# A change to a kernel

A Trainium2 kernel in raw Bass. Each change is traced through the code before it is run; then its result is given, and at the end why.

## The inputs

From the reference program:

~~~python
kernel_name = 'mk_gps_d2_gnn_r8_d6e15e'
~~~

The reference program's inputs, by name, type and shape:

~~~text
x: float32 [6250, 256]
src: int32 [200000]
dst: int32 [200000]
edge_type_8: int32 [200000]
L0_gnn_W: float32 [8, 256, 256]
L0_gnn_W_root: float32 [256, 256]
L0_gnn_bias: float32 [256]
L0_mix_Wqkv: float32 [256, 768]
L0_mix_Wproj: float32 [256, 256]
L0_mix_bproj: float32 [256]
L0_mix_ln_g: float32 [256]
L0_mix_ln_b: float32 [256]
L0_mix_Wg1: float32 [256, 64]
L0_mix_bg1: float32 [64]
L0_mix_Wg2: float32 [64, 256]
L0_mix_bg2: float32 [256]
L0_ffn_W_fx: float32 [256, 512]
L0_ffn_b_fx: float32 [512]
L0_ffn_W_x: float32 [256, 512]
L0_ffn_b_x: float32 [512]
L0_ffn_W_slice: float32 [64, 64]
L0_ffn_b_slice: float32 [64]
L0_ffn_W_q: float32 [64, 64]
L0_ffn_W_k: float32 [64, 64]
L0_ffn_W_v: float32 [64, 64]
L0_ffn_W_out: float32 [512, 256]
L0_ffn_b_out: float32 [256]
L0_ffn_temperature: float32 [1, 8, 1, 1]
L1_gnn_w_neigh: float32 [256, 256]
L1_gnn_w_self: float32 [256, 256]
L1_gnn_b_self: float32 [256]
L1_mix_Wqkv: float32 [1536, 256]
L1_mix_Wout: float32 [256, 512]
L1_mix_bout: float32 [256]
L1_ffn_router_w: float32 [8, 256]
L1_ffn_w1: float32 [8, 256, 256]
L1_ffn_b1: float32 [8, 256]
L1_ffn_w2: float32 [8, 256, 256]
L1_ffn_b2: float32 [8, 256]
~~~

## The kernel

This version passes the check below. Parts that the changes do not touch are left out, as marked.

~~~python
import concourse.bass as bass
from concourse import mybir
from contextlib import ExitStack
FP32 = mybir.dt.float32
BF16 = mybir.dt.bfloat16
I32 = mybir.dt.int32
U16 = mybir.dt.uint16
ALU = mybir.AluOpType
ACT = mybir.ActivationFunctionType
AX = mybir.AxisListType.X
P = 128
N = 6250
C = 256
KC = C // P
NT = -(-N // P)
# ... lines 16 to 18 left out
R = 8
ET = -(-E // P)
GRP = 4
G = -(-ET // GRP)
T = G * GRP
BPB = 4
NPR = -(-(G + NT - 1) // BPB) * BPB
# ... lines 26 to 31 left out
TB = -(-ET // P)
# ... lines 33 to 35 left out
PROWS = 80
SCAT = 20
# ... lines 38 to 46 stand in the diff
SPARE = NST - -(-2 * N // P)
REG = NE * CAPT + SPARE
OR = 6
def build(nc, x, src, dst, etype, gnn0_w, gnn0_root, gnn0_bias, mix_wqkv, mix_wq_t, mix_wproj, mix_bproj,
# ... lines 51 to 55 left out
    with ctx:
# ... lines 57 to 118 left out
        def sem(name):
            name = share.get(name, (name, 0))[0]
            if name not in sems:
                sems[name] = ctx.enter_context(nc.semaphore(name))
            return sems[name]
# ... lines 124 to 134 left out
        swt_d = dram("slice_weights_t", (NT, P, 512))
# ... lines 136 to 139 left out
        acc = sb("acc", [P, NT, C])
        idx_t = sb("idx_t", [P, TW], I32)
        dl_t = sb("dl_t", [P, (NPR + 4) * GRP])
# ... lines 143 to 154 left out
        ident = sb("ident", [P, P])
        identb = sb("identb", [P, P], BF16)
        iota = sb("iota", [P, P])
        ones = sb("ones", [P, P])
# ... lines 159 to 164 left out
        tri_b = sb("tri_b", [P, P], BF16)
        ones_b = sb("ones_b", [P, P], BF16)
# ... lines 167 to 170 left out
        bank = [ctx.enter_context(nc.psum_tensor(f"bank{i}", [P, 512], FP32)) for i in range(8)]
# ... lines 172 to 174 left out
            def take(self, cols, dt=FP32, parts=P):
                words_ = -(-cols // 2) if dt in (BF16, U16) else cols
                a = arena[0:parts, self.at:self.at + words_]
                self.at += words_
                assert self.at <= 30000, self.at
                return a if dt == FP32 else a.bitcast(dt)
        ar = Arena()
# ... lines 182 to 231 left out
        ar = Arena(sort_at)
# ... lines 233 to 235 left out
        ar = Arena()
# ... lines 237 to 263 left out
        after_norm0 = max(ar.at, 13400)
        ar = Arena(after_norm0)
        c_oh = [ar.take(GRP * P, BF16).rearrange("p (j n) -> p j n", j=GRP) for _ in range(CPT)]
        c_toh = [ar.take(GRP * R, BF16).rearrange("p (j n) -> p j n", j=GRP) for _ in range(CPT)]
        zerob = ar.take(512, BF16)
        ar = Arena(after_norm0)
# ... lines 270 to 275 stand in the diff
        oht = [ar.take(GRP * P, BF16) for _ in range(BPB)]
        wsel = [ar.take(GRP * 3 * R).rearrange("p (j k n) -> p j k n", j=GRP, k=3) for _ in range(2)]
# ... lines 278 to 280 left out
        ar = Arena(0)
# ... lines 282 to 290 left out
        ar = Arena(after_weights0)
# ... lines 292 to 306 left out
        ar = Arena()
# ... lines 308 to 342 left out
        f_sum = ar.take(4)
        f_rsum = ar.take(4)
# ... lines 345 to 351 stand in the diff
        a_veps = [ar.take(1) for _ in range(2)]
        a_rstd = [ar.take(1) for _ in range(2)]
# ... lines 354 to 358 left out
        a_sw = [ar.take(512) for _ in range(2)]
        a_swt = [ar.take(512) for _ in range(2)]
        after_a = ar.at
        ar = Arena(after_a)
# ... lines 363 to 366 left out
        ar = Arena()
# ... lines 368 to 371 left out
        w_rt = ar.take(KC * 8).rearrange("p (k n) -> p k n", k=KC)
# ... lines 373 to 378 left out
        kv_at = ar.at
        logits = ar.take(NT * 8).rearrange("p (t e) -> p t e", e=8)
        pick = [ar.take(NT * 8).rearrange("p (t e) -> p t e", e=8) for _ in range(2)]
# ... lines 382 to 389 stand in the diff
        r_nt = ar.take(8)
# ... lines 391 to 404 left out
        ar = Arena(kv_at)
# ... lines 406 to 419 left out
        ar = Arena(after_c)
        c_x3 = [ar.take(C) for _ in range(3)]
        c_x4t = [ar.take(C) for _ in range(2)]
# ... lines 423 to 427 left out
        ar = Arena(after_norm0)
# ... lines 429 to 434 left out
        x4 = [ar.take(C) for _ in range(XR)]
        ar = Arena(x4_at)
# ... lines 437 to 439 left out
        ar = Arena(after_c)
# ... lines 441 to 445 left out
        def upto(step, value):
            return sem(step), value + share.get(step, (step, 0))[1]
        def due(value):
            return not isinstance(value, int) or value > 0
        def alone(eng):
            eng.nop(nofuse=True)
        def node_tiles(eng):
            yield 0, 0, 0
            yield 1, 1, 0
            with eng.Fori(1, NT // 2) as i:
                yield 2 * i, 0, i
                yield 2 * i + 1, 1, i
            yield NT - 1, 0, NT // 2
# ... lines 459 to 464 left out
        def skewed(eng):
            none = (None, None, None)
# ... lines 467 to 472 left out
        def is_last(t):
            return isinstance(t, int) and t == NT - 1
        def rows_of(t):
            return LAST if is_last(t) else P
# ... lines 477 to 486 left out
        def tile(v, t):
            return v[t, :, :] if isinstance(t, int) else v[bass.ds(t, 1), :, :].rearrange("a p c -> (a p) c")
        def at(v, t):
            return v[:, t, :] if isinstance(t, int) else v[:, bass.ds(t, 1), :].rearrange("p a c -> p (a c)")
        def span(v, start, n):
            return v[:, start:start + n] if isinstance(start, int) else v[:, bass.ds(start, n)]
# ... lines 493 to 517 left out
        def staged(eng):
            def stages(u):
                return [(u - k, (u - k) % 2, (u - k) // 2) if 0 <= u - k < NT else (None, None, None) for k in range(3)]
            for u in range(4):
                yield stages(u)
            with eng.Fori(2, NT // 2) as i:
                yield [(2 * i, 0, i), (2 * i - 1, 1, i - 1), (2 * i - 2, 0, i - 1)]
                yield [(2 * i + 1, 1, i), (2 * i, 0, i), (2 * i - 1, 1, i - 1)]
            for u in range(NT - 1, NT + 2):
                yield stages(u)
# ... lines 528 to 533 stand in the diff
                yield w
        def load_indices(sp, pre, chunk, half):
            first = chunk * (RS * GRP)
            sp.dma_start(idx_s[:, RS * GRP * half:RS * GRP * (half + 1)], span(idx_t, first, RS * GRP)).then_inc(sem(f"{pre}_idx{half}"), 16)
# ... lines 538 to 556 left out
        def gather_rows(pool, pre, table):
            for i, n in chunks(pool):
                for h in range(n):
# ... lines 560 to 567 left out
                    for j in range(GRP):
                        k = GRP * h + j
                        at_ = C * (GRP * slot + j)
                        pool.indirect_dma_start(
                            out=ring[:, at_:at_ + C], out_offset=None, in_=table,
                            in_offset=bass.IndirectOffsetOnAxis(ap=idx_s[:, k:k + 1], axis=0),
# ... lines 574 to 577 left out
        def _(sp):
# ... lines 579 to 585 left out
            full = words[0:TB * P * P, :].rearrange("(b t e) o -> t b (e o)", t=P, e=P)
# ... lines 587 to 691 left out
            for i in expert_tiles(sp):
                at_ = windows(sp, i * SPB, SPB, tile_row, REG - 1)
# ... lines 694 to 706 left out
        def _(pool):
            pool.iota(iota_i, pattern=[[1, P]], base=0, channel_multiplier=0).then_inc(sem("iotas"), 1)
            pool.iota(col_i, pattern=[[0, 1]], base=0, channel_multiplier=1).then_inc(sem("iotas"), 1)
            pool.memset(ones[:, :], 1.0).then_inc(sem("const"), 1)
            pool.memset(mhalf[:, :], -0.5).then_inc(sem("const"), 1)
            pool.memset(e_pad, PAD_DST << 16).then_inc(sem("words_packed"), 1)
            pool.iota(pair_i, pattern=[[1, NPR + 4]], base=0, channel_multiplier=0).then_inc(sem("iotas"), 1)
            pool.memset(onesb, 1.0).then_inc(sem("table_pad"), 1)
            pool.memset(ones_b[:, :], 1.0).then_inc(sem("const"), 1)
# ... lines 716 to 724 left out
            with pool.If(unsorted > 0):
                pool.wait_ge(*upto("q_posi", 1))
                with pool.Fori(0, ECOLS // SCAT) as i:
                    pool.tensor_copy(q_islot, span(q_posi, i * SCAT, SCAT)).then_inc(sem("q_slots"), 1)
                    pool.tensor_copy(q_wslot, span(e_dst, i * SCAT, SCAT)).then_inc(sem("q_slots"), 1)
                    pool.wait_ge(*upto("q_slots", 2 * i + 2))
                    alone(pool)
                    for k in range(SCAT):
                        pool.indirect_dma_start(
                            out=words[0:E, :], out_offset=bass.IndirectOffsetOnAxis(ap=q_islot[:, k:k + 1], axis=0),
                            in_=q_wslot[:, k:k + 1], in_offset=None).then_inc(sem("q_scattered"), 16)
# ... lines 736 to 740 left out
            for t, s, n in node_tiles(pool):
# ... lines 742 to 746 left out
                pool.tensor_copy(at(acc, t), bias0_b).then_inc(sem("n0_init"), 1)
            pool.wait_ge(*upto("n0_gvar", 1))
            pool.tensor_tensor(grstd[:, :], grstd[:, :], mhalf[:, 0:1].broadcast_to([P, NT]), ALU.pow).then_inc(sem("n0_grstd"), 1)
# ... lines 750 to 753 left out
            gather_rows(pool, "g0", y_table)
            if phase_end(pool):
# ... lines 756 to 766 stand in the diff
            for t in range(NT):
                s = t % 2
                pool.wait_ge(*upto("f2_var", t + 1))
                pool.tensor_tensor(a_rstd[s], a_veps[s], mhalf[:, 0:1], ALU.pow).then_inc(sem("f2_rstd"), 1)
# ... lines 771 to 776 left out
            def scatter(t):
                if t % RB == 0:
                    pool.wait_ge(*upto("r_pos", t // RB + 1))
                r = rows_of(t)
# ... lines 781 to 797 stand in the diff
                for h in range(SPB):
                    pool.wait_ge(*upto("s_y", i * SPB + h + 1))
                    alone(pool)
# ... lines 801 to 804 left out
            for t in range(NT):
# ... lines 806 to 808 left out
                for k in range(2):
                    pool.indirect_dma_start(
                        out=o_y[t % OR][k][0:r, :], out_offset=None, in_=ys_d[:, :],
                        in_offset=bass.IndirectOffsetOnAxis(ap=posy[0:r, t, k:k + 1], axis=0)).then_inc(sem(f"o_in{t % OR}"), 16)
            phase_end(pool)
        @block.scalar
        def _(act):
            if phase_end(act):
                return
            for t, s, n in skewed(act):
                if s[0] is not None:
# ... lines 820 to 822 left out
                    for b_ in range(4):
                        act.wait_ge(*upto(f"n0_y_mm{b_}", t_ + 1))
                        act.activation(ysb[s_][:, 512 * b_:512 * b_ + 512], bank[b_][:, :], ACT.Copy).then_inc(sem("n0_y_act"), 1)
                if t[0] is not None:
# ... lines 827 to 832 left out
                    act.activation(xnt[s_], bank[4][:, 0:C], ACT.Copy).then_inc(sem("n0_xnt"), 1)
# ... lines 834 to 853 left out
            for i, m1, m2 in gather_bodies(act):
                groups = windows(act, i * BPB + BPB, BPB, grp, G - 1)
                for h in range(BPB):
# ... lines 857 to 859 left out
                    if m1 is not None and h == 1:
# ... lines 861 to 863 left out
                        act.activation(m_ek, bank[4][:, 0:C], ACT.Exp).then_inc(sem("m1_ek"), 1)
# ... lines 865 to 868 left out
                    if m1 is not None and h == 3:
# ... lines 870 to 872 left out
                        act.activation(hg, g_b, ACT.Gelu, scale=-1.0).then_inc(sem("m1_hg"), 1)
# ... lines 874 to 876 left out
                        act.activation(hgt, bank[4][0:64, C + 64:C + 64 + P], ACT.Copy).then_inc(sem("m1_hgt"), 1)
# ... lines 878 to 888 left out
                    if m2 is not None and h == 1:
# ... lines 890 to 893 left out
                        if not is_last(m2):
# ... lines 895 to 898 left out
                            load_queries(m2 + 1, LAST if isinstance(m2, int) and m2 == NT - 2 else P)
                    if m2 is not None and h == 2:
# ... lines 901 to 903 left out
                        act.activation(m_prt, bank[2][:, 0:C], ACT.Copy).then_inc(sem("m2_prt"), 1)
            act.wait_ge(*upto("m2_out", NT))
            act.dma_start(rows(xm_d, NT - 1), m_out).then_inc(sem("m2_st"), 16)
# ... lines 907 to 930 stand in the diff
                act.wait_ge(*upto("fs_max", j + 1))
                act.activation(f_s2[:, P * j:P * j + P], f_s[:, P * j:P * j + P], ACT.Exp, bias=f_max[:, j:j + 1],
                               scale=1.0, accum_out=f_sum[:, j:j + 1]).then_inc(sem("fs_exp"), 1)
            if phase_end(act):
                return
            for (t, s, n), (tb, sb_, nb), (t_, s_, n_) in stepped():
                if tb is not None:
                    act.wait_ge(*upto("f2_t", tb + 1))
                    if due(tb - 1):
                        act.wait_ge(*upto("f2_z_mm", tb - 1))
                        act.wait_ge(*upto(f"f2_xnt_out{sb_}", 16 * nb))
                    act.activation(a_xnt[sb_], bank[2][:, 0:C], ACT.Copy).then_inc(sem("f2_xnt"), 1)
                    act.wait_ge(*upto("f2_xnt", tb + 1))
                    act.dma_start(tile(xnt3_d, tb), a_xnt[sb_]).then_inc(sem(f"f2_xnt_out{sb_}"), 16)
                if t_ is not None:
# ... lines 946 to 948 left out
                    act.activation(k_z[s_], bank[3][:, 0:C], ACT.Copy).then_inc(sem("f2_z"), 1)
                if t is not None:
                    act.wait_ge(*upto("f2_x2", t + 1))
                    act.activation(acc[:, t, :], k_x2[s], ACT.Copy, scale=degm[:, t:t + 1]).then_inc(sem("f2_keep"), 1)
            for s in range(2):
# ... lines 954 to 962 stand in the diff
                            act.wait_ge(*upto("kv_ss", m1))
                        act.activation(k_sq[:, 0:512], bank[2][:, :], ACT.Square).then_inc(sem("kv_sqk"), 1)
                        act.wait_ge(*upto("kv_v_mm", m1 + 1))
                        act.activation(k_sq[:, 512:1024], bank[3][:, :], ACT.Square).then_inc(sem("kv_sqv"), 1)
                        if due(m1):
                            act.wait_ge(*upto("kv_dots_mm", m1))
                        act.activation(k_v, bank[3][:, :], ACT.Copy).then_inc(sem("kv_v"), 1)
# ... lines 970 to 981 left out
                    if m2 is not None and h == 2 and not is_last(m2):
                        act.wait_ge(*upto("kq_mm", m2 + 1))
                        alone(act)
# ... lines 985 to 991 stand in the diff
                        act.wait_ge(*upto("c_r_mm", t_ - 1))
                    act.activation(c_x4t[s_], bank[2][:, 0:C], ACT.Copy).then_inc(sem("c_x4t"), 1)
                if t is not None:
# ... lines 995 to 1005 stand in the diff
                act.wait_ge(*upto("s_h_mm", q + 1))
                if due(q - 2):
                    act.wait_ge(*upto("s_y_mm", q - 2))
                for f in range(KC):
                    bias = b1_c[:, bass.ds(ex, 1), f:f + 1].rearrange("p a k -> p (a k)")
                    act.activation(s_h[s][f], bank[2 + s][:, P * f:P * f + P], ACT.Gelu, bias=bias).then_inc(sem("s_h"), 1)
            act.wait_ge(*upto("w_moe_in", 64))
            for i in expert_tiles(act):
                ex = windows(act, i * SPB + 1, SPB + 1, tile_exp, NE - 1)
                for h in range(SPB):
# ... lines 1016 to 1019 left out
                    act.activation(s_w1[h % 3], own, ACT.Copy).then_inc(sem("s_w1"), 1)
# ... lines 1021 to 1025 left out
        def _(dve):
            step = [0]
            def chain(ins):
                step[0] += 1
                ins.then_inc(sem("dve_chain"), 1)
                dve.wait_ge(sem("dve_chain"), step[0])
# ... lines 1032 to 1154 left out
            def variance(pre, src_, st, mv_, ve, t, ready):
                dve.wait_ge(*upto(*ready))
                alone(dve)
                dve.bn_stats(st, src_).then_inc(sem(pre + "_st"), 1)
                dve.wait_ge(*upto(pre + "_st", t + 1))
                alone(dve)
                dve.bn_aggr(mv_, st).then_inc(sem(pre + "_ag"), 1)
                dve.wait_ge(*upto(pre + "_ag", t + 1))
                dve.tensor_scalar(ve, mv_[:, 1:2], EPS, None, ALU.add).then_inc(sem(pre + "_var"), 1)
            def one_hots(v, wide, values, g):
                return dve.tensor_tensor(v, iota[:, 0:wide].unsqueeze(1).broadcast_to([P, GRP, wide]),
                                         span(values, g * GRP, GRP).unsqueeze(2).broadcast_to([P, GRP, wide]), ALU.is_equal)
# ... lines 1167 to 1216 left out
            rest = cnt[:, :, :]
            for k in range(3):
                part = rc3[:, :, R * k:R * k + R]
                chain(dve.tensor_copy(part, rest))
                if k < 2:
                    chain(dve.tensor_copy(rc_part, part))
                    chain(dve.tensor_tensor(rc_rest, rest, rc_part, ALU.subtract))
                    rest = rc_rest
# ... lines 1225 to 1351 left out
            dve.tensor_copy(bx3, bx_c.unsqueeze(2).broadcast_to([P, 4, 3])).then_inc(sem("rtemp"), 1)
# ... lines 1353 to 1357 left out
            for k in range(KC):
                dve.tensor_tensor(heads(w_log[:, k, :]), heads(bank[k][:, :]), rtemp_b.unsqueeze(2).broadcast_to([P, 8, 64]), ALU.mult).then_inc(sem("w_log"), 1)
            chain(dve.tensor_tensor(b_log, bank[3][0:3, :], bslice8, ALU.add))
# ... lines 1361 to 1367 stand in the diff
                    if due(t_ - 1):
                        dve.wait_ge(*upto("f1_lg", t_ - 1))
                    dve.tensor_reduce(a_max[s_], heads(lg[:, :]), AX, ALU.max).then_inc(sem("f1_mx"), 1)
                    dve.wait_ge(*upto("f1_mx", t_ + 1))
# ... lines 1372 to 1389 stand in the diff
                    dve.wait_ge(*upto("f1_sm", t_ + 1))
                    dve.reciprocal(a_rsum[s_], a_sum[s_]).then_inc(sem("f1_rs"), 1)
                    dve.wait_ge(*upto("f1_rs", t_ + 1))
                    if due(t_ - 1):
                        dve.wait_ge(*upto("f1_swt_mm", t_ - 1))
                        dve.wait_ge(*upto("f1_u_mm", t_ - 1))
                    dve.tensor_tensor(heads(a_sw[s_]), heads(a_ex[s_]), a_rsum[s_].unsqueeze(2).broadcast_to([P, 8, 64]), ALU.mult).then_inc(sem("f1_sw"), 1)
            four = range(4)
            blk = lambda v, j: v[:, P * j:P * j + P]
            dve.wait_ge(*upto("f1_u_mm", NT))
# ... lines 1400 to 1434 left out
            for (t, s, n), (t_, s_, n_), _ in stepped():
                if t_ is not None:
# ... lines 1437 to 1439 left out
                    dve.tensor_scalar(a_xn[s_][:, 0:C], k_x2[s_], a_mv[s_][:, 0:1], a_rstd[s_], ALU.subtract, ALU.mult).then_inc(sem("f2_xn"), 1)
                if t is not None:
# ... lines 1442 to 1445 left out
                    dve.tensor_tensor(k_x2[s], acc[:, t, :], bank[s][:, 0:C], ALU.add).then_inc(sem("f2_x2"), 1)
# ... lines 1447 to 1458 stand in the diff
                chain(dve.tensor_scalar(kv_mean[:, k, :], kv_mean[:, k, :], 1.0 / 64, None, ALU.mult))
                dve.tensor_tensor(heads(w_kv1[:, k, :], 16), heads(w_kv1[:, k, :], 16),
                                  kv_mean[:, k, :].unsqueeze(2).broadcast_to([P, 16, 64]), ALU.subtract).then_inc(sem("w_kv"), 1)
            def keys_values(m, h, k):
# ... lines 1463 to 1493 left out
                if (h, k) == (3, 4):
# ... lines 1495 to 1501 left out
                    dve.tensor_tensor(heads(k_kn), heads(bank[2][:, :]), k_rs.unsqueeze(2).broadcast_to([P, 8, 64]), ALU.mult).then_inc(sem("kv_kn"), 1)
# ... lines 1503 to 1515 left out
            def add_own(m, h, added):
# ... lines 1517 to 1520 left out
                if h == 2:
                    dve.wait_ge(*upto("kq_mm", m + 1))
                    dve.wait_ge(*upto("g1_add", added))
                    dve.scalar_tensor_tensor(at(acc, m), bank[6][:, 0:C], col(degm, m), at(acc, m), ALU.mult, ALU.add).then_inc(sem("kq_add"), 1)
                    dve.wait_ge(*upto("kq_add", m + 1))
            for i, m1, m2 in gather_bodies(dve):
                ws = sum_windows(i)
# ... lines 1528 to 1534 stand in the diff
                    add_sum("g1", g - 1, ws[h], (h + 3) % BPB)
# ... lines 1536 to 1544 left out
            chain(dve.tensor_scalar(tri_b[:, :], iota[:, :], pcol[:, 0:1], None, ALU.is_gt))
            chain(dve.tensor_scalar(desc8, iota[:, 0:8], -1.0, 8.0, ALU.mult, ALU.add))
            chain(dve.tensor_scalar(base8, iota[:, 0:8], float(CAPT * P), None, ALU.mult))
            row8 = iota[:, 0:8]
            chain(dve.tensor_tensor(upto8, row8.unsqueeze(1).broadcast_to([P, 8, 8]), row8.unsqueeze(2).broadcast_to([P, 8, 8]), ALU.is_le))
# ... lines 1550 to 1561 stand in the diff
                    dve.wait_ge(*upto("r_exp", b_ + 1))
                    chain(dve.tensor_reduce(rb[1], ra[1], AX, ALU.add))
                    chain(dve.reciprocal(rb[1], rb[1]))
                    chain(dve.tensor_tensor(ra[0], ra[1], each(rb[1]), ALU.mult))
                if part in (2, 4):
                    k, probs = (0, ra[0]) if part == 2 else (1, ra[1])
                    chain(dve.tensor_reduce(rb[3 + k], probs, AX, ALU.max))
                    chain(dve.tensor_tensor(ra[2], probs, each(rb[3 + k]), ALU.is_ge))
                    chain(dve.tensor_tensor(ra[2], ra[2], desc, ALU.mult))
                if part in (3, 5):
                    k = 0 if part == 3 else 1
                    chain(dve.tensor_reduce(rb[2], ra[2], AX, ALU.max))
                    chain(dve.tensor_tensor(pick[k][:, sl, :], desc, each(rb[2]), ALU.is_equal))
# ... lines 1575 to 1590 stand in the diff
                        chain(dve.tensor_copy(pos[:, sl, k], posf[:, sl, k]))
                    chain(dve.tensor_tensor(rb[5], rb[3], rb[4], ALU.add))
                    chain(dve.tensor_scalar(rb[5], rb[5], 1e-12, None, ALU.max))
# ... lines 1594 to 1606 stand in the diff
                if tb is not None:
                    dve.wait_ge(*upto("c_x3", tb + 1))
                    dve.bn_stats(c_stats[sb_], c_x3[tb % 3]).then_inc(sem("c_st"), 1)
                    dve.wait_ge(*upto("c_st", tb + 1))
# ... lines 1611 to 1623 stand in the diff
            dve.wait_ge(*upto("r_count_mm", 1))
            chain(dve.tensor_tensor(zero_row[:, :], bank[5][0:1, 0:8], base8[0:1, :], ALU.add))
# ... lines 1626 to 1638 left out
            dve.tensor_tensor(tile_row[:, :], r_row, iota[0:1, 0:NST], ALU.add).then_inc(sem("r_tiles"), 1)
# ... lines 1640 to 1677 left out
        def _(pe):
            mm = pe.matmul
            def transposes(dst_, src_, n_=KC):
                for k in range(n_):
                    last = pe.transpose(dst_[:, P * k:P * k + P], src_[:, P * k:P * k + P], ident[:, :])
                return last
# ... lines 1684 to 1892 left out
            mm(bank[2][:, 0:8], ones[0:1, :], rtemp_r, start=True, stop=True).then_inc(sem("wl_mm"), 1)
            for j in range(4):
# ... lines 1895 to 1907 stand in the diff
                    pe.wait_ge(*upto("f1_xnt", t + 1))
# ... lines 1909 to 1926 stand in the diff
                for j in range(4):
                    last = pe.transpose(bank[k][:, P * j:P * j + P], f_u[:, j, P * k:P * k + P], ident[:, :])
# ... lines 1929 to 1962 left out
            for (t, s, n), (tb, sb_, nb), (t_, s_, n_) in stepped():
# ... lines 1964 to 1971 left out
                if tb is not None:
                    pe.wait_ge(*upto("f2_xn", tb + 1))
# ... lines 1974 to 2033 left out
            for i, m1, m2 in gather_bodies(pe):
                groups = windows(pe, i * BPB, BPB, grp, G - 1)
                for h in range(BPB):
                    g = i * BPB + h
                    pe.wait_ge(*upto("g1_oh", g + 1))
# ... lines 2039 to 2046 left out
                return
            def ranks(b_):
# ... lines 2049 to 2078 stand in the diff
                return
            def rows_in(q, h, back):
# ... lines 2081 to 2150 left out
~~~

## The check

Each version is built for the chip and then run in the instruction-level simulator with its race detector on. The run must end, and the outputs must be finite and agree with the reference within bounds. A version can fail by a data race, a semaphore race, a deadlock, NaN or inf, wrong values, a read of memory that it has not written, or a refusal by the build. The simulator fills memory that was never written with NaN and refuses most reads of bytes that still belong to an earlier tile.

## Change 1, to the kernel above

~~~diff
--- before.py
+++ after.py
@@ -38,9 +38,9 @@
 PAD_DST = 8191
 EPS = 1e-5
 NE = 8
-RB = 7
-NBT = NT // RB
-XR = 3 * RB
+RB = 5
+NBT = -(-NT // RB)
+XR = 4 * RB
 CAPT = -(-N // P) + 1
 NST = (2 * N + NE * (P - 1)) // P
 SPB = 15
@@ -270,6 +270,7 @@
         ring = ar.take(RS * GRP * C)
         idx_s = ar.take(CH * GRP, I32)
         oh = [ar.take(GRP * P).rearrange("p (j n) -> p j n", j=GRP) for _ in range(4)]
+        off_sq = [ar.take(GRP * P).rearrange("p (j n) -> p j n", j=GRP) for _ in range(2)]
         woh = [ar.take(GRP * P).rearrange("p (j n) -> p j n", j=GRP) for _ in range(2)]
         drow = [ar.take(GRP * P, U16) for _ in range(BPB)]
         tohb = [ar.take(GRP * R, BF16).rearrange("p (j n) -> p j n", j=GRP) for _ in range(BPB)]
@@ -345,7 +346,7 @@
         f_at = ar.take(512)
         f_ost = ar.take(512)
         a_xin = [ar.take(C) for _ in range(2)]
-        a_xn = [ar.take(C + 1) for _ in range(2)]
+        a_xn = [ar.take(C + 1) for _ in range(4)]
         a_xnt = [ar.take(C) for _ in range(2)]
         a_stats = [ar.take(6) for _ in range(2)]
         a_mv = [ar.take(2) for _ in range(2)]
@@ -382,8 +383,8 @@
         picked = ar.take(NT * 8, BF16).rearrange("p (t e) -> p t e", e=8)
         seen = ar.take((NBT + 1) * 8, BF16).rearrange("p (b e) -> p b e", e=8)
         seen_f = ar.take(8)
-        ra = [ar.take(RB * 8).rearrange("p (t e) -> p t e", e=8) for _ in range(3)]
-        rb = [ar.take(RB) for _ in range(6)]
+        r_all = [ar.take(RB * 8).rearrange("p (t e) -> p t e", e=8) for _ in range(3)]
+        r_each = [ar.take(RB) for _ in range(6)]
         desc8 = ar.take(8)
         base8 = ar.take(8)
         upto8 = ar.take(64).rearrange("p (e j) -> p e j", j=8)
@@ -528,6 +529,10 @@
         def stepped():
             for u in range(NT + 2):
                 yield [(u - k, (u - k) % 2, (u - k) // 2) if 0 <= u - k < NT else (None, None, None) for k in range(3)]
+        def deep():
+            none = (None, None, None)
+            for u in range(NT + 3):
+                yield [(u - k, (u - k) % 2, (u - k) // 2) if 0 <= u - k < NT else none for k in range(4)]
         def target_windows(eng):
             yield 0
             with eng.Fori(1, NT) as w:
@@ -756,11 +761,11 @@
                 return
             for v in (wsl_bd, wq_bd, wk_bd, wv_bd):
                 pool.memset(v, 0.0).then_inc(sem("bd_zeroed"), 1)
-            for s in range(2):
+            for s in range(4):
                 pool.memset(a_xn[s][:, C:C + 1], 1.0).then_inc(sem("a_ones"), 1)
-            for t, s, n in node_tiles(pool):
+            for t in range(NT):
+                s = t % 2
                 pool.wait_ge(*upto("f1_var", t + 1))
-                alone(pool)
                 pool.tensor_tensor(a_rstd[s], a_veps[s], mhalf[:, 0:1], ALU.pow).then_inc(sem("f1_rstd"), 1)
             if phase_end(pool):
                 return
@@ -781,17 +786,17 @@
                 for k in range(2):
                     pool.indirect_dma_start(
                         out=xs_d[:, :], out_offset=bass.IndirectOffsetOnAxis(ap=pos[0:r, t, k:k + 1], axis=0),
-                        in_=x4[t % XR][0:r, :], in_offset=None).then_inc(sem(f"x4_out{t // RB % 3}"), 16)
-            for _, (t, s, n), (t_, s_, n_) in stepped():
+                        in_=x4[t % XR][0:r, :], in_offset=None).then_inc(sem(f"x4_out{t // RB % 4}"), 16)
+            for _, (t, s, n), _, (td, sd, nd) in deep():
                 if t is not None:
                     pool.wait_ge(*upto("c_var", t + 1))
                     pool.tensor_tensor(c_rstd[s], c_veps[s], mhalf[:, 0:1], ALU.pow).then_inc(sem("c_rstd"), 1)
-                if t_ is not None and t_ >= RB + 5:
-                    scatter(t_ - RB - 5)
-            for t in range(NT - RB - 5, NT):
+                if td is not None and td >= RB + 3:
+                    scatter(td - RB - 3)
+            for t in range(NT - RB - 3, NT):
                 scatter(t)
-            for j in range(3):
-                pool.wait_ge(*upto(f"x4_out{j}", 16 * 2 * RB * len(range(j, NBT, 3))))
+            for j in range(4):
+                pool.wait_ge(*upto(f"x4_out{j}", 16 * 2 * sum(min(RB, NT - RB * b_) for b_ in range(j, NBT, 4))))
             if phase_end(pool):
                 return
             for i in expert_tiles(pool):
@@ -907,24 +912,25 @@
             act.wait_ge(*upto("m2_st", 16 * NT))
             if phase_end(act):
                 return
-            for _, (t, s, n), (t_, s_, n_) in staged(act):
-                if t is not None:
-                    act.wait_ge(*upto("f1_t", t + 1))
-                    if due(t - 1):
-                        act.wait_ge(*upto("f1_l_mm", t - 1))
-                    act.activation(a_xnt[s], bank[0][:, 0:C], ACT.Copy).then_inc(sem("f1_xnt"), 1)
+            for _, (tb, sb_, nb), (t_, s_, n_), (td, sd, nd) in deep():
+                if td is not None:
+                    act.wait_ge(*upto("f1_swt_mm", td + 1))
+                    if due(td - 1):
+                        act.wait_ge(*upto(f"f1_swt_out{sd}", 16 * nd))
+                    act.activation(a_swt[sd], bank[3][:, :], ACT.Copy).then_inc(sem("f1_swt"), 1)
+                if tb is not None:
+                    act.wait_ge(*upto("f1_t", tb + 1))
+                    if due(tb - 1):
+                        act.wait_ge(*upto("f1_l_mm", tb - 1))
+                    act.activation(a_xnt[sb_], bank[0][:, 0:C], ACT.Copy).then_inc(sem("f1_xnt"), 1)
                 if t_ is not None:
                     act.wait_ge(*upto("f1_lg", t_ + 1))
                     if due(t_ - 1):
                         act.wait_ge(*upto("f1_sw", t_ - 1))
                     act.activation(a_ex[s_], a_lg[s_], ACT.Exp).then_inc(sem("f1_ex"), 1)
-                    act.wait_ge(*upto("f1_swt_mm", t_ + 1))
-                    if due(16 * n_):
-                        act.wait_ge(*upto(f"f1_swt_out{s_}", 16 * n_))
-                    act.activation(a_swt[s_], bank[3][:, :], ACT.Copy).then_inc(sem("f1_swt"), 1)
-                    act.wait_ge(*upto("f1_swt", t_ + 1))
-                    alone(act)
-                    act.dma_start(tile(swt_d, t_), a_swt[s_]).then_inc(sem(f"f1_swt_out{s_}"), 16)
+                if td is not None:
+                    act.wait_ge(*upto("f1_swt", td + 1))
+                    act.dma_start(tile(swt_d, td), a_swt[sd]).then_inc(sem(f"f1_swt_out{sd}"), 16)
             for s in range(2):
                 act.wait_ge(*upto(f"f1_swt_out{s}", 16 * (NT // 2 + 1 - s)))
             for j in range(4):
@@ -954,9 +960,22 @@
                 act.wait_ge(*upto(f"f2_xnt_out{s}", 16 * (NT // 2 + 1 - s)))
             if phase_end(act):
                 return
+            def targets1(g, h):
+                sq = off_sq[h % 2]
+                if due(g - 1):
+                    act.wait_ge(*upto("g1_oh", g - 1))
+                for j in range(GRP):
+                    act.activation(sq[:, j, :], iota[:, :], ACT.Square, scale=-1.0, bias=span(dl_t, g * GRP + j, 1)).then_inc(sem("g1_sq"), 1)
+                act.wait_ge(*upto("g1_sq", GRP * (g + 1)))
+                if due(g - 3):
+                    act.wait_ge(*upto("g1_sum_mm", g - 3))
+                act.activation(oh[h], sq, ACT.Relu, scale=-1.0, bias=ones[:, 0:1]).then_inc(sem("g1_oh"), 1)
             act.dma_start(k_xnt, tile(xnt3_d, 0)).then_inc(sem("kv_in"), 16)
+            targets1(0, 0)
+            targets1(1, 1)
             for i, m1, m2 in gather_bodies(act):
                 for h in range(BPB):
+                    targets1(i * BPB + h + 2, (h + 2) % BPB)
                     if m1 is not None and h == 0:
                         act.wait_ge(*upto("kv_k_mm", m1 + 1))
                         if due(m1):
@@ -985,7 +1004,7 @@
                         act.dma_start(k_xnt, tile(xnt3_d, m2 + 1)).then_inc(sem("kv_in"), 16)
             if phase_end(act):
                 return
-            for (t, s, n), _, (t_, s_, n_) in stepped():
+            for (t, s, n), _, (t_, s_, n_), (td, sd, nd) in deep():
                 if t_ is not None:
                     act.wait_ge(*upto("c_x4_t", t_ + 1))
                     if due(t_ - 1):
@@ -995,11 +1014,12 @@
                     if due(t - 2):
                         act.wait_ge(*upto("c_x34", t - 2))
                     act.activation(c_x3[t % 3], acc[:, t, :], ACT.Copy, scale=rdeg[:, t:t + 1]).then_inc(sem("c_x3"), 1)
-                if t_ is not None and t_ >= RB and t_ % RB == 1:
-                    act.wait_ge(*upto("r_exp_in", t_ // RB))
-                    act.activation(ra[1], ra[0], ACT.Exp).then_inc(sem("r_exp"), 1)
+                if td is not None and td >= RB and td % RB == 0:
+                    act.wait_ge(*upto("r_exp_in", td // RB))
+                    act.activation(r_all[1], r_all[0], ACT.Exp).then_inc(sem("r_exp"), 1)
             act.wait_ge(*upto("r_exp_in", NBT))
-            act.activation(ra[1], ra[0], ACT.Exp).then_inc(sem("r_exp"), 1)
+            rest = NT - RB * (NBT - 1)
+            act.activation(r_all[1][:, 0:rest, :], r_all[0][:, 0:rest, :], ACT.Exp).then_inc(sem("r_exp"), 1)
             if phase_end(act):
                 return
             def activate(q, s, ex):
@@ -1361,7 +1381,13 @@
             chain(dve.tensor_tensor(heads(b_log), heads(b_log), rtemp_b[0:3, :].unsqueeze(2).broadcast_to([3, 8, 64]), ALU.mult))
             split3(b_log3, b_log, part3).then_inc(sem("w_log"), 1)
             split3(bout3, bout_r, part3[:, 0:C]).then_inc(sem("w_log"), 1)
-            for (t, s, n), (tb, sb_, nb), (t_, s_, n_) in staged(dve):
+            for (t, s, n), (tb, sb_, nb), (t_, s_, n_), _ in deep():
+                if tb is not None:
+                    dve.wait_ge(*upto("f1_rstd", tb + 1))
+                    if due(tb - 3):
+                        dve.wait_ge(*upto("f1_t", tb - 3))
+                        dve.wait_ge(*upto("f1_u_mm", tb - 3))
+                    dve.tensor_scalar(a_xn[tb % 4][:, 0:C], acc[:, tb, :], a_mv[sb_][:, 0:1], a_rstd[sb_], ALU.subtract, ALU.mult).then_inc(sem("f1_xn"), 1)
                 if t_ is not None:
                     lg = bank[1 + s_]
                     dve.wait_ge(*upto("f1_l_mm", t_ + 1))
@@ -1372,18 +1398,12 @@
                     if due(t_ - 1):
                         dve.wait_ge(*upto("f1_ex", t_ - 1))
                     dve.tensor_tensor(heads(a_lg[s_]), heads(lg[:, :]), a_max[s_].unsqueeze(2).broadcast_to([P, 8, 64]), ALU.subtract).then_inc(sem("f1_lg"), 1)
-                if tb is not None:
-                    dve.wait_ge(*upto("f1_rstd", tb + 1))
-                    if due(tb - 1):
-                        dve.wait_ge(*upto("f1_t", tb - 1))
-                        dve.wait_ge(*upto("f1_u_mm", tb - 1))
-                    dve.tensor_scalar(a_xn[sb_][:, 0:C], at(acc, tb), a_mv[sb_][:, 0:1], a_rstd[sb_], ALU.subtract, ALU.mult).then_inc(sem("f1_xn"), 1)
                 if t is not None:
                     dve.wait_ge(*upto(f"f1_in{s}", 16 * (n + 1)))
                     if due(t - 1):
                         dve.wait_ge(*upto("f1_xn", t - 1))
-                    dve.scalar_tensor_tensor(at(acc, t), at(acc, t), 0.0, a_xin[s], ALU.max, ALU.add).then_inc(sem("f1_x1"), 1)
-                    variance("f1", at(acc, t), a_stats[s], a_mv[s], a_veps[s], t, ("f1_x1", t + 1))
+                    dve.scalar_tensor_tensor(acc[:, t, :], acc[:, t, :], 0.0, a_xin[s], ALU.max, ALU.add).then_inc(sem("f1_x1"), 1)
+                    variance("f1", acc[:, t, :], a_stats[s], a_mv[s], a_veps[s], t, ("f1_x1", t + 1))
                 if t_ is not None:
                     dve.wait_ge(*upto("f1_ex", t_ + 1))
                     dve.tensor_reduce(a_sum[s_], heads(a_ex[s_]), AX, ALU.add).then_inc(sem("f1_sm"), 1)
@@ -1447,12 +1467,6 @@
                     variance("f2", k_x2[s], a_stats[s], a_mv[s], a_veps[s], t, ("f2_x2", t + 1))
             if phase_end(dve):
                 return
-            def targets1(g, h):
-                if due(g - 3):
-                    dve.wait_ge(*upto("g1_sum_mm", g - 3))
-                one_hots(oh[h], P, dl_t, g).then_inc(sem("g1_oh"), 1)
-            targets1(0, 0)
-            targets1(1, 1)
             dve.wait_ge(*upto("w_kv_in", 16))
             for k in range(KC):
                 chain(dve.tensor_reduce(kv_mean[:, k, :], heads(w_kv1[:, k, :], 16), AX, ALU.add))
@@ -1528,7 +1542,6 @@
                 for h in range(BPB):
                     g = i * BPB + h
                     beside = (lambda k: None) if m1 is None else (lambda k: keys_values(m1, h, k))
-                    targets1(g + 2, (h + 2) % BPB)
                     beside(0)
                     beside(1)
                     beside(2)
@@ -1550,12 +1563,15 @@
             chain(dve.memset(seen[:, 0, :], 0.0))
             chain(dve.memset(picked[:, NT - 1, :], 0.0))
             def route(b_, part):
-                sl = slice(RB * b_, RB * b_ + RB)
-                big = [P, RB, 8]
+                nt = min(RB, NT - RB * b_)
+                sl = slice(RB * b_, RB * b_ + nt)
+                big = [P, nt, 8]
+                ra = [v[:, 0:nt, :] for v in r_all]
+                rb = [v[:, 0:nt] for v in r_each]
                 each = lambda v: v.unsqueeze(2).broadcast_to(big)
                 desc = desc8.unsqueeze(1).broadcast_to(big)
                 if part == 0:
-                    dve.wait_ge(*upto("c_r", RB * b_ + RB))
+                    dve.wait_ge(*upto("c_r", RB * b_ + nt))
                     chain(dve.tensor_reduce(rb[0], logits[:, sl, :], AX, ALU.max))
                     dve.tensor_tensor(ra[0], logits[:, sl, :], each(rb[0]), ALU.subtract).then_inc(sem("r_exp_in"), 1)
                 if part == 1:
@@ -1575,16 +1591,16 @@
                 if part == 3:
                     chain(dve.scalar_tensor_tensor(ra[1], pick[0][:, sl, :], -2.0, ra[0], ALU.mult, ALU.add))
                 if part == 5:
-                    full = RB if b_ < NBT - 1 else RB - 1
+                    full = nt if b_ < NBT - 1 else nt - 1
                     whole = slice(RB * b_, RB * b_ + full)
                     chain(dve.tensor_tensor(picked[:, whole, :], pick[0][:, whole, :], pick[1][:, whole, :], ALU.add))
-                    if full < RB:
+                    if full < nt:
                         chain(dve.tensor_tensor(picked[0:LAST, NT - 1, :], pick[0][0:LAST, NT - 1, :], pick[1][0:LAST, NT - 1, :], ALU.add))
                     chain(dve.tensor_reduce(seen_f, picked[:, sl, :].rearrange("p t e -> p e t"), AX, ALU.add))
                     dve.tensor_tensor(seen[:, b_ + 1, :], seen[:, b_, :], seen_f, ALU.add).then_inc(sem("r_sel"), 1)
                 if part == 6:
                     dve.wait_ge(*upto("r_rank_mm", b_ + 1))
-                    chain(dve.tensor_tensor(ra[0], bank[4][:, 0:8 * RB].rearrange("p (t e) -> p t e", e=8), base8.unsqueeze(1).broadcast_to(big), ALU.add))
+                    chain(dve.tensor_tensor(ra[0], bank[4][:, 0:8 * nt].rearrange("p (t e) -> p t e", e=8), base8.unsqueeze(1).broadcast_to(big), ALU.add))
                     for k in range(2):
                         chain(dve.tensor_tensor(ra[2], ra[0], pick[k][:, sl, :], ALU.mult))
                         chain(dve.tensor_reduce(posf[:, sl, k], ra[2], AX, ALU.add))
@@ -1594,13 +1610,13 @@
                     chain(dve.reciprocal(rb[5], rb[5]))
                     chain(dve.tensor_tensor(cw[:, sl, 0], rb[3], rb[5], ALU.mult))
                     dve.tensor_tensor(cw[:, sl, 1], rb[4], rb[5], ALU.mult).then_inc(sem("r_pos"), 1)
-            for (t, s, n), (tb, sb_, nb), (t_, s_, n_) in stepped():
+            for (t, s, n), (tb, sb_, nb), (t_, s_, n_), (td, sd, nd) in deep():
                 if t_ is not None:
                     dve.wait_ge(*upto("c_rstd", t_ + 1))
                     if due(t_ - 1):
                         dve.wait_ge(*upto("c_x4_t", t_ - 1))
                     if t_ >= XR and t_ % RB == 0:
-                        dve.wait_ge(*upto(f"x4_out{t_ // RB % 3}", 16 * 2 * RB * (t_ // XR)))
+                        dve.wait_ge(*upto(f"x4_out{t_ // RB % 4}", 16 * 2 * RB * (t_ // XR)))
                     dve.tensor_scalar(x4[t_ % XR], c_x3[t_ % 3], c_mv[s_][:, 0:1], c_rstd[s_], ALU.subtract, ALU.mult).then_inc(sem("c_xn"), 1)
                     dve.wait_ge(*upto("c_xn", t_ + 1))
                     dve.tensor_tensor(at(acc, t_), c_x3[t_ % 3], x4[t_ % XR], ALU.add).then_inc(sem("c_x34"), 1)
@@ -1611,13 +1627,14 @@
                     dve.bn_aggr(c_mv[sb_], c_stats[sb_]).then_inc(sem("c_ag"), 1)
                     dve.wait_ge(*upto("c_ag", tb + 1))
                     dve.tensor_scalar(c_veps[sb_], c_mv[sb_][:, 1:2], EPS, None, ALU.add).then_inc(sem("c_var"), 1)
-                if t_ is not None:
-                    dve.wait_ge(*upto("c_r_mm", t_ + 1))
-                    dve.tensor_copy(at(logits, t_), bank[3][:, 0:8]).then_inc(sem("c_r"), 1)
-                    if t_ >= RB:
-                        for part in ((0,), (1, 2), (3, 4), (5,), (6,), (), ())[t_ % RB]:
-                            route(t_ // RB - 1, part)
-            for part in range(RB):
+                if td is not None:
+                    dve.wait_ge(*upto("c_r_mm", td + 1))
+                    dve.tensor_copy(at(logits, td), bank[3][:, 0:8]).then_inc(sem("c_r"), 1)
+                    for b_ in range(NBT):
+                        after = td - min(RB * b_ + RB, NT) + 1
+                        for part in ((0,), (1, 2, 3), (4, 5), (6,))[after] if 0 <= after < 4 else ():
+                            route(b_, part)
+            for part in range(1, 7):
                 route(NBT - 1, part)
             each8 = lambda v: v.unsqueeze(1).broadcast_to([P, 8, 8])
             eachi = lambda v: v[0:1, :].unsqueeze(1).broadcast_to([1, NST, 8])
@@ -1895,13 +1912,27 @@
                 last = mm(bank[3][0:3, P * j:P * j + P], bx3[:, j, :], wsl_bd, start=True, stop=True)
             last.then_inc(sem("wl_mm"), 1)
             pe.wait_ge(*upto("w_log", 4))
-            pe.wait_ge(*upto("a_ones", 2))
-            for _, (t, s, n), (t_, s_, n_) in staged(pe):
+            pe.wait_ge(*upto("a_ones", 4))
+            for _, (t, s, n), _, (t_, s_, n_) in deep():
+                if t_ is not None:
+                    pe.wait_ge(*upto("f1_sw", t_ + 1))
+                    if due(t_):
+                        pe.wait_ge(*upto("f1_swt", t_))
+                    for j in range(4):
+                        last = pe.transpose(bank[3][:, P * j:P * j + P], a_sw[s_][:, P * j:P * j + P], ident[:, :])
+                    last.then_inc(sem("f1_swt_mm"), 1)
                 if t is not None:
                     pe.wait_ge(*upto("f1_xn", t + 1))
                     if due(t):
                         pe.wait_ge(*upto("f1_xnt", t))
-                    transposes(bank[0], a_xn[s]).then_inc(sem("f1_t"), 1)
+                    transposes(bank[0], a_xn[t % 4]).then_inc(sem("f1_t"), 1)
+                if t_ is not None:
+                    r = rows_of(t_)
+                    for j in range(4):
+                        last = mm(bank[4 + j][:, 0:257], a_sw[s_][0:r, P * j:P * j + P], a_xn[t_ % 4][0:r, :],
+                                  start=t_ == 0, stop=is_last(t_), skip_group_check=True)
+                    last.then_inc(sem("f1_u_mm"), 1)
+                if t is not None:
                     if due(t - 1):
                         pe.wait_ge(*upto("f1_lg", t - 1))
                     mm(bank[1 + s][:, :], ones_b[0:3, :], b_log3, start=True, stop=False)
@@ -1909,18 +1940,6 @@
                     for k in range(KC):
                         last = mm(bank[1 + s][:, :], a_xnt[s][:, P * k:P * k + P], w_log[:, k, :], start=False, stop=k == KC - 1)
                     last.then_inc(sem("f1_l_mm"), 1)
-                if t_ is not None:
-                    r = rows_of(t_)
-                    pe.wait_ge(*upto("f1_sw", t_ + 1))
-                    if due(t_):
-                        pe.wait_ge(*upto("f1_swt", t_))
-                    for j in range(4):
-                        last = pe.transpose(bank[3][:, P * j:P * j + P], a_sw[s_][:, P * j:P * j + P], ident[:, :])
-                    last.then_inc(sem("f1_swt_mm"), 1)
-                    for j in range(4):
-                        last = mm(bank[4 + j][:, 0:257], a_sw[s_][0:r, P * j:P * j + P], a_xn[s_][0:r, :],
-                                  start=isinstance(t_, int) and t_ == 0, stop=is_last(t_), skip_group_check=True)
-                    last.then_inc(sem("f1_u_mm"), 1)
             blk = lambda v, j: v[:, P * j:P * j + P]
             pe.wait_ge(*upto("fs_u", 4))
             for k in range(KC):
@@ -2049,30 +2068,31 @@
                 pe.wait_ge(*upto("r_sel", b_ + 1))
                 if due(b_):
                     pe.wait_ge(*upto("r_pos", b_))
-                at_ = bank[4][:, 0:8 * RB]
-                mm(at_, tri_b[:, :], picked[:, RB * b_:RB * b_ + RB, :].rearrange("p t e -> p (t e)"), start=True, stop=False)
+                nt = min(RB, NT - RB * b_)
+                at_ = bank[4][:, 0:8 * nt]
+                mm(at_, tri_b[:, :], picked[:, RB * b_:RB * b_ + nt, :].rearrange("p t e -> p (t e)"), start=True, stop=False)
                 if b_:
-                    mm(at_.rearrange("p (t e) -> p t e", e=8), ones_b[:, :], seen[:, b_, :].unsqueeze(1).broadcast_to([P, RB, 8]), start=False, stop=False)
-                for j in range(RB - 1):
-                    left = RB - 1 - j
-                    last = mm(bank[4][:, 8 * (j + 1):8 * RB].rearrange("p (t e) -> p t e", e=8), ones_b[:, :],
-                              picked[:, RB * b_ + j, :].unsqueeze(1).broadcast_to([P, left, 8]), start=False, stop=j == RB - 2)
+                    mm(at_.rearrange("p (t e) -> p t e", e=8), ones_b[:, :], seen[:, b_, :].unsqueeze(1).broadcast_to([P, nt, 8]), start=False, stop=False)
+                for j in range(nt - 1):
+                    left = nt - 1 - j
+                    last = mm(bank[4][:, 8 * (j + 1):8 * nt].rearrange("p (t e) -> p t e", e=8), ones_b[:, :],
+                              picked[:, RB * b_ + j, :].unsqueeze(1).broadcast_to([P, left, 8]), start=False, stop=j == nt - 2)
                 last.then_inc(sem("r_rank_mm"), 1)
-            for (t, s, n), (tb, sb_, nb), (t_, s_, n_) in stepped():
+            for _, _, (t_, s_, n_), (td, sd, nd) in deep():
+                if td is not None:
+                    pe.wait_ge(*upto("c_x4t", td + 1))
+                    if due(td):
+                        pe.wait_ge(*upto("c_r", td))
+                    for k in range(KC):
+                        last = mm(bank[3][:, 0:8], c_x4t[sd][:, P * k:P * k + P], w_rt[:, k, :], start=k == 0, stop=k == KC - 1)
+                    last.then_inc(sem("c_r_mm"), 1)
                 if t_ is not None:
                     pe.wait_ge(*upto("c_xn", t_ + 1))
                     if due(t_):
                         pe.wait_ge(*upto("c_x4t", t_))
                     transposes(bank[2], x4[t_ % XR]).then_inc(sem("c_x4_t"), 1)
-                if t_ is not None:
-                    pe.wait_ge(*upto("c_x4t", t_ + 1))
-                    if due(t_):
-                        pe.wait_ge(*upto("c_r", t_))
-                    for k in range(KC):
-                        last = mm(bank[3][:, 0:8], c_x4t[s_][:, P * k:P * k + P], w_rt[:, k, :], start=k == 0, stop=k == KC - 1)
-                    last.then_inc(sem("c_r_mm"), 1)
-                    if t_ >= RB and t_ % RB == 4:
-                        ranks(t_ // RB - 1)
+                if td is not None and td >= RB + 2 and td % RB == 2:
+                    ranks(td // RB - 1)
             ranks(NBT - 1)
             mm(bank[5][:, 0:8], ones_b[:, :], seen[:, NBT, :], start=True, stop=True).then_inc(sem("r_count_mm"), 1)
             if phase_end(pe):
~~~

### Trace

1. Hunks in order.
- Constants: `RB` 7→5, `NBT` 7→10, `XR` 21→20.
- Arena: new `off_sq` (two [P,512] fp32 tiles). `a_xn` goes from 2 slots to 4. `ra`/`rb` become `r_all`/`r_each`.
- New generator `deep()`: four stages, NT+3 steps.
- Pool: four `a_ones` memsets, an unrolled `f1_rstd` loop, scatter delayed by RB+3 over four `x4_out` semaphores.
- ACT: f1 re-staged (`a_swt`, `a_xnt`, `a_ex`, bank 0, bank 3), `targets1` added (`g1_sq`, `g1_oh`, `oh`), c-phase Exp re-timed.
- DVE: f1 re-staged, `targets1` removed, `route` sized by `nt`, c-phase re-staged.
- PE: f1 reordered, `ranks` sized by `nt`, `c_r_mm` moved one stage later.

2. Constants. N=6250 gives NT=49 and LAST=106. NBT=10; batches 0..8 hold 5 tiles and batch 9 holds 4 (tiles 45..48). `seen` is sized by NBT+1=11 and the count matmul reads `seen[:, NBT, :]`, so both follow.

3. Space. `off_sq` adds 1024 words and `a_xn` adds 514. The route buffers go from 168+42+32=242 words to 120+30+44=194, and `x4` loses 256. `take` asserts 30000, but RS and most takes are left out, so the totals cannot be formed. Later takes follow `ar.at`, so they move with it.

4. f1 slots of `a_xn`. DVE writes `a_xn[tb % 4]` after `f1_t` and `f1_u_mm` reach tb-3. At tb=4 that is 1, so tile 0 has been transposed and multiplied; at tb=48 it is 45, so tile 44 is done. That is the previous tenant exactly. Column C comes from the four memsets, and PE waits `a_ones` 4 before reading it. f2 uses only slots 0 and 1.

5. f1 statistics with two slots. Is `a_mv[s]` overwritten while xn still reads it? At tile t, DVE waits `f1_xn` t-1, which completes xn of t-2, before x1 and `variance`. Pool writes `a_rstd[s]` only after `f1_var` t+1, behind that same wait. `a_veps[s]` of t-2 was read before `f1_rstd` t-1, and DVE at tb=t-1 has already waited for count t. These close.

6. f1 softmax slots. `a_lg[s_]` waits `f1_ex` t_-1. `a_ex[s_]` waits `f1_sw` t_-1. `a_sw[s_]` waits both `f1_swt_mm` and `f1_u_mm` at t_-1. Each count means tile t_-2 is finished. `a_rsum[s_]` is rewritten after `f1_ex` t_+1, whose ACT instruction itself waited `f1_sw` t_-1, so the older multiply is complete.

7. f1 PSUM.
- Bank 0: PE waits `f1_xnt` t before rewriting.
- Banks 1/2: `f1_lg` t-1 covers the reduce and the subtract of t-2.
- Bank 3: PE waits `f1_swt` t_, so ACT has left it.
- Banks 4..7 start only at t_==0, and no other matmul in the loop opens a group there.

8. f1 output. At td=2, nd=1 and ACT waits 16 on `f1_swt_out0`; at td=3 it waits 16 on `f1_swt_out1`. At td=1 the guard is off and the slot is fresh. The DMA issues after `f1_swt` td+1. The tail waits 16·25 and 16·24, matching 25 even and 24 odd tiles.

9. f1 deadlock, middle step u.
- DVE xn(u-1) needs the variance from step u-1.
- PE starts with the transpose of u-3, needing `f1_sw` from DVE step u-1, then the transpose of u-1.
- ACT then copies swt(u-3) and xnt(u-1), and waits for `f1_lg`(u-2).
- DVE makes `f1_lg` from `f1_l_mm`(u-2), which PE issued at step u-1. It then waits `f1_ex`(u-2) from ACT step u.

No edge returns to a later step. At u=51 only td=48 remains for PE and ACT, and DVE has already left `f1_sw` at 49.

10. `targets1` on ACT: is the arithmetic still a one-hot? Square of (dl-iota), then Relu(1-sq), gives 1 at equality and 0 at any other integer. The Trainium skill's ScalarE page states ACTIVATE as func(scale·in+bias) with [128,1] pointer operands, so the `dl_t` column and `ones[:, 0:1]` are legal biases. A register-held bias column already appears in `activate`. A NaN in a pad column would now enter as a bias. The largest g is NPR+1 and `dl_t` spans NPR+4 groups; its writers are left out, although the old code read these same columns.

11. `targets1` ordering. `off_sq[h % 2]` is shared with g-2, and `g1_oh` g-1 says that Relu finished. h parity equals g parity because BPB=4. The Relu waits `g1_sq` 4(g+1), all four squares. `oh[h]` is shared with g-4, and `g1_sum_mm` g-3 releases it. PE reads at `g1_oh` g+1.

Could ACT starve PE? At step g ACT makes group g+2 and waits only for the sum of g-2; PE at g needs a tile made two steps earlier. The cross waits printed for ACT concern the same body or the one before. Removing the DVE copy also removes a DVE wait on `g1_sum_mm`; `add_sum`, which reads those banks, has its body left out.

12. c-phase PE/ACT/DVE. `c_x4t[s_]` waits `c_r_mm` t_-1, releasing tile t_-2. PE td waits `c_x4t` td+1 and `c_r` td, guarding bank 3. For the transpose of t_, `c_x4t` t_ guards bank 2. PE now does td before t_; at step 8 it needs `c_x4t` of tile 5 (ACT step 7), then `c_xn` of tile 6 (DVE step 8, first). No cycle.

13. Route schedule for batch 0.
- td=4: part 0.
- td=5: parts 1,2,3; ACT exponentiates at td=5 after `r_exp_in` 1.
- td=6: parts 4,5, raising `r_sel`.
- td=7: PE `ranks(0)` waits `r_sel` 1 and DVE part 6 waits `r_rank_mm` 1. Before `ranks`, PE needs only `c_xn` of tile 8, which DVE issues at that step's start.

ACT runs at td=5..45, nine Exps; PE ranks at td=7..47, nine calls. For batch 9, `after` is 0 at td=48, then `range(1, 7)` runs the other parts, with `rest`=4 and `ranks(9)`. With nt=4, `full`=3 covers 45..47 and row 48 is added on 0:LAST over the memset. The last matmul stops at j=2.

14. Scatter. Pool handles scatter(td-8), so batch b starts at u=5b+11, after part 6 at DVE u=5b+10. The loop reaches tile 40 and the tail does 41..48. DVE reuse at tile 20 waits `x4_out0` 160=5·2·16; tile 40 waits 320; tile 45 waits `x4_out1` 320. Pool finished batch 0 at step 15, well before DVE step 22. Final totals are 15, 14, 10 and 10 tiles times 32, all right.

15. Semaphore names. `x4_out3` and `g1_sq` are new, `a_ones` counts 4, route counts reach 10, and `g1_oh` changes engine. The `share` table and its bases are left out, so a collision there cannot be checked.

16. Weighing. No printed line yields a race, cycle or wrong index. The riskiest new access is ACT's rewriting of `off_sq`/`oh`, closed by `g1_oh` g-1 and `g1_sum_mm` g-3. Residual risk lies in the hidden `share` bases and arena totals. The forecast is a pass.

Verdict before the run: it passes the check (chance of passing: 81 in 100).

### Result

The version passed the check. It also gave the right result on a Trainium2 chip.

## Why change 1 passed

A near version produced NaN or inf:

~~~text
NonfiniteError: dt.float32@arena_set+6816:[[30000, 128], [1, 40]]_acted has 1024 nonfinite elements, 20%
~~~

From that version to this one:

~~~diff
--- before.py
+++ after.py
@@ -1019,5 +1019,6 @@
                     act.activation(r_all[1], r_all[0], ACT.Exp).then_inc(sem("r_exp"), 1)
             act.wait_ge(*upto("r_exp_in", NBT))
-            act.activation(r_all[1], r_all[0], ACT.Exp).then_inc(sem("r_exp"), 1)
+            rest = NT - RB * (NBT - 1)
+            act.activation(r_all[1][:, 0:rest, :], r_all[0][:, 0:rest, :], ACT.Exp).then_inc(sem("r_exp"), 1)
             if phase_end(act):
                 return
~~~

Batch 9 is the place to break: `RB = 5` leaves it four tiles of 49, while `r_all` still has five rows of 8. Part 0 of `route` writes only `v[:, 0:nt, :]`, so with `nt` = 4 row 4 of `r_all[0]` keeps batch 8's part 6: `bank[4]` plus `base8`, that is slot numbers.

`base8` steps by `CAPT * P` = 6400. Even column 0 likely holds a rank far above 89, where fp32 exp overflows. The near version ran the last Exp over all five rows. Its message fits: a `[1, 40]` pattern on 128 partitions is 5120 elements, and one row of 8 is 1024, exactly 20%.

`act.activation(r_all[1][:, 0:rest, :], r_all[0][:, 0:rest, :], ACT.Exp)` with `rest` = 49 − 45 = 4 leaves that row out. The rule comes from the check and the message: inf in an activation's result (`_acted`) fails, even in a row that `route` does not read for batch 9. By the code the infs would not reach an output; on a chip, not run for the near version.

The earlier kernel was safe because seven batches of seven fill 49 tiles, so part 0 overwrote each row first.

The trace in hindsight. Step 13 decided it: it recounted batch 9 and noted "`rest`=4". It did not say that row 4 of `r_all[0]` holds slot numbers that overflow Exp, and step 16 ranked `off_sq`/`oh` as riskiest instead, so the real risk was closed only in part.

Step 13 is false in "PE needs only `c_xn` of tile 8": step td=7 also waits `c_x4t` 8 and `c_r` 7, though both are raised one step earlier. Step 11 is false in "waits only for the sum of g-2": `targets1` also waits `g1_oh` and `g1_sq`, both raised by ACT itself.

The pass settles for this run the open doubts on arena totals, `share` bases, `dl_t` pad columns and the hidden `add_sum`. Steps 3, 10, 11 and 15 rested on those left-out lines.

To carry over. When a batch size stops dividing the tile count, check that each engine's instruction on the shared batch buffer, not just the routine that slices it, is cut to the short last batch, and what the uncut rows still hold.
